# A change to a kernel

A Trainium2 kernel in raw Bass. Each change is traced through the code before it is run; then its result is given, and at the end why.

## The inputs

From the reference program:

~~~python
kernel_name = 'mk_recurrent_d1_jaxref_r4_8a3611'
~~~

The reference program's inputs, by name, type and shape:

~~~text
L0_attn_x: float32 [1, 4096, 256]
L0_attn_time_decay: float32 [256]
L0_attn_time_first: float32 [256]
L0_attn_time_mix_k: float32 [1, 1, 256]
L0_attn_time_mix_v: float32 [1, 1, 256]
L0_attn_time_mix_r: float32 [1, 1, 256]
L0_attn_Wk: float32 [256, 256]
L0_attn_Wv: float32 [256, 256]
L0_attn_Wr: float32 [256, 256]
L0_attn_Wo: float32 [256, 256]
L0_ffn_cn_w1: float32 [256, 256]
L0_ffn_cn_b1: float32 [256]
L0_ffn_cn_w2: float32 [256, 128]
L0_ffn_cn_b2: float32 [128]
L0_ffn_cn_w3: float32 [128, 64]
L0_ffn_cn_b3: float32 [64]
L0_ffn_cn_w4: float32 [64, 1]
L0_ffn_cn_b4: float32 [1]
L0_ffn_gc_w1: float32 [256, 128]
L0_ffn_gc_b1: float32 [128]
L0_ffn_gc_w2: float32 [128, 64]
L0_ffn_gc_b2: float32 [64]
L0_ffn_gc_w3: float32 [64, 1]
L0_ffn_gc_b3: float32 [1]
L0_ffn_adaptive_range: float32 [1]
~~~

## The kernel

This version passes the check below. Parts that the changes do not touch are left out, as marked.

~~~python
from contextlib import ExitStack
import concourse.bass as bass
from concourse import mybir
F32 = mybir.dt.float32
ALU = mybir.AluOpType
ACT = mybir.ActivationFunctionType
AX_X = mybir.AxisListType.X
P = 128
EXP_LN_SET = "natural_log_exp_and_others"
LN_EPS = 1e-5
NEG_INF = -1e38
BASE_COUPLING = 0.1
# ... lines 13 to 20 stand in the diff
    def __init__(self, tiles, base, reg=None):
        self.tiles, self.base, self.reg = tiles, base, reg
    def live(self, lag):
        return 0 <= self.base - lag < self.tiles
    def count(self, lag, per_tile, k=0):
        const = per_tile * (self.base - lag) + k
        if self.reg is None:
            return max(0, min(const, per_tile * self.tiles))
        assert const > 0
        return self.reg * per_tile + const
    def round(self, chain, per_round, k=0):
        const = per_round * (self.base - max(NET_LAG[chain], 0) + 1) + k
        return const if self.reg is None else self.reg * per_round + const
    def tile(self, lag):
        return self.base - lag if self.reg is None else self.reg + (self.base - lag)
def rwkv_coupled_ffn(nc, x, vec, wk_t, wv_t, wr_t, wo_t, cn_w1, cn_w2, cn_w3, cn_w4, gc_w1, gc_w2, gc_w3, out):
    T, C = x.shape
    M = C // P
    TN = 512
    NT = T // TN
    SUB = TN // P
# ... lines 42 to 48 stand in the diff
    with ExitStack() as ctx:
        def sb(name, *shape):
            return ctx.enter_context(nc.sbuf_tensor(name, [P, *shape], F32))
        def sem(name):
            return ctx.enter_context(nc.semaphore(name))
        vecs = sb("vecs", NVEC)
        w_kvr = sb("w_kvr", 3, M, C)
        w_o = sb("w_o", M, C)
        w_c1 = sb("w_c1", M, C)
        w_c2 = sb("w_c2", M, D2)
        w_c3 = sb("w_c3", D3)
        w_c4 = sb("w_c4", P)
        w_g1 = sb("w_g1", M, D2)
        w_g2 = sb("w_g2", D3)
        w_g3 = sb("w_g3", P)
        ident = sb("ident", P)
# ... lines 65 to 68 left out
        half_g3 = sb("half_g3", 1)
# ... lines 70 to 73 left out
        stats = sb("stats", NT, SUB, 6)
        meanvar = sb("meanvar", NT, SUB, 2)
        var_eps = sb("var_eps", NT, SUB)
        power = sb("power", SUB)
        rstd = sb("rstd", NT, SUB)
        shift = sb("shift", NT, SUB)
        tile_sums = sb("tile_sums", M, NT)
        ctx_sum = sb("ctx_sum", M)
        ctx_mean = sb("ctx_mean", M)
        g_h1 = sb("g_h1", 1)
        g_h2 = sb("g_h2", 1)
        g_tanh = sb("g_tanh", 1)
        xt = sb("xt", M, 1 + T)
        diff = sb("diff", M, TN)
        mixed = sb("mixed", 3, M, TN)
        kv = sb("kv", 2, M, TN)
        r_tanh = sb("r_tanh", M, TN)
        rel = sb("rel", M, TN)
        ex = sb("ex", 4, M, TN)
        STATE_Y, TOKEN_Y, STATE_W, TOKEN_W = range(4)
        opq = sb("opq", 3, M, 1 + TN)
        b2v = sb("b2v", M, TN)
        den = sb("den", M, TN)
# ... lines 97 to 106 stand in the diff
        state = [sb(f"state_{c}", M, TN) for c in range(CYCLES)]
        o_tanh = sb("o_tanh", SUB, C)
        gate = sb("gate", SUB, C)
        resid = sb("resid", SUB, C)
        XS = 4
        x_stage = ex[:, :, :, :].rearrange("p a m t -> p a (m t)").rearrange("p a (s c) -> p a s c", c=C)
# ... lines 113 to 118 stand in the diff
        s_wg = sem("global_weights_loaded")
        s_wt = sem("rwkv_weights_loaded")
        s_x = [sem(f"x_loaded_{i}") for i in range(XS)]
        s_zero = sem("ident_zeroed")
        s_ident = sem("ident_ready")
        s_init = sem("carries_ready")
        s_decay = sem("decay_ready")
        s_const = sem("constants_ready")
        s_power = sem("power_ready")
        s_stat = sem("stats_done")
        s_mv = sem("meanvar_done")
        s_ve = sem("variance_plus_eps_done")
        s_rstd = sem("rstd_done")
        s_shift = sem("shift_done")
        s_xn_v = sem("xn_vector_done")
# ... lines 134 to 136 left out
        s_xe = sem("xt_stored")
        s_sum = sem("context_summed")
        s_mean = sem("context_mean_done")
        s_gp = sem("global_layer_done")
        s_ga = sem("global_act_done")
        s_alpha = sem("alpha_ready")
        s_diff = sem("diff_done")
        s_mix = sem("mix_done")
        s_kvr = sem("kvr_done")
        s_kv = sem("kv_stored")
        s_r = sem("r_stored")
        s_rt = sem("r_tanh_done")
        s_o = sem("o_scanned")
        s_rel = sem("rel_done")
# ... lines 151 to 158 left out
        s_den = sem("den_done")
        s_bv = sem("bv_done")
        s_num = sem("num_done")
        s_numr = sem("num_times_r_done")
        s_carry = sem("carry_done")
        s_ln = sem("ln_done")
        s_rec = sem("rec_done")
        s_y = sem("y_done")
# ... lines 167 to 173 left out
        s_th = [sem(f"tanh_done_{c}") for c in range(CYCLES)]
# ... lines 175 to 178 left out
        s_ot = sem("o_tanh_done")
        s_gate = sem("gate_done")
        s_proj = sem("out_projected")
        s_z = sem("gated_done")
        s_xr = sem("residual_loaded")
        s_add = sem("sum_done")
        s_out = sem("out_stored")
        def run_slots(eng, slot_body):
            for j in range(LOOPS[0][0]):
                slot_body(Slot(NT, j))
            for first, end in LOOPS:
                with eng.Fori(0, end - first) as i:
                    slot_body(Slot(NT, first, i))
            for j in range(LOOPS[-1][1], SLOTS):
                slot_body(Slot(NT, j))
        def xt_cols(slot, lag, first=1):
            if slot.reg is None:
# ... lines 196 to 205 stand in the diff
        @block.sync
        def _(sp):
            def rows(w):
                return w.rearrange("(k p) n -> p k n", p=P)
            def load_x(g):
                if g >= XS:
                    sp.wait_ge(s_xn_v, g - XS + 1)
                    sp.wait_ge(s_xn_s, 2 * (g - XS + 1))
                    sp.wait_ge(s_xn_p, g - XS + 1)
                sp.dma_start(x_stage[:, g % XS, :, :], x_tiles[g]).then_inc(s_x[g % XS], 16)
            def load_w(dst, src, loaded):
                sp.dma_start(dst, src).then_inc(loaded, 16)
            load_x(0)
            sp.dma_start(vecs[:, :], vec).then_inc(s_vec, 16)
            load_x(1)
            load_w(w_c1[:, :, :], rows(cn_w1), s_wc)
            load_x(2)
            load_w(w_c2[:, :, :], rows(cn_w2), s_wc)
            load_x(3)
            load_w(w_c3[:, :], cn_w3, s_wc)
            load_w(w_c4[0:D3, :], cn_w4, s_wc)
            load_x(4)
            load_w(w_g1[:, :, :], rows(gc_w1), s_wg)
            load_w(w_g2[:, :], gc_w2, s_wg)
            load_w(w_g3[0:D3, :], gc_w3, s_wg)
            load_x(5)
            for i, w in enumerate((wk_t, wv_t, wr_t)):
                load_w(w_kvr[:, i, :, :], rows(w), s_wt)
            load_x(6)
            load_w(w_o[:, :, :], rows(wo_t), s_wt)
            load_x(7)
            def slot_body(s):
# ... lines 238 to 247 stand in the diff
            pool.wait_ge(s_zero, 1)
            nc.gpsimd.affine_select(out=ident[:, :], in_=ident[:, :], compare_op=ALU.not_equal, fill=1.0,
                                    base=0, pattern=[[-1, P]], channel_multiplier=1).then_inc(s_ident, 1)
            nc.gpsimd.memset(xt[:, :, 0:1], 0.0).then_inc(s_init, 1)
            nc.gpsimd.memset(opq[:, 0, :, 0:1], NEG_INF).then_inc(s_init, 1)
            nc.gpsimd.memset(opq[:, 1:3, :, 0:1], 0.0).then_inc(s_init, 1)
            pool.wait_ge(s_init, 3)
            nc.gpsimd.memset(power[:, :], -0.5).then_inc(s_power, 1)
            pool.wait_ge(s_power, 1)
            def inverse_std(g):
                pool.wait_ge(s_mv, SUB * (g + 1))
                nc.gpsimd.tensor_scalar(var_eps[:, g, :], meanvar[:, g, :, 1], 1.0, LN_EPS, ALU.mult,
# ... lines 260 to 265 stand in the diff
                    inverse_std(g + 1)
                pool.wait_ge(s_shift, g + 1)
                if g >= 2:
# ... lines 269 to 281 stand in the diff
                                            ALU.add).then_inc(s_add, 1)
            run_slots(pool, slot_body)
        @block.scalar
        def _(act):
            act.wait_ge(s_vec, 16)
            nc.scalar.activation(decay_pos[:, :], vecs[:, DECAY:DECAY + M], ACT.Exp).then_inc(s_decay, 1)
            act.wait_ge(s_const, 7)
            def gelu1(c, round_start):
                for m in range(M):
                    act.wait_ge(s_h1[c], round_start(c, M, m + 1))
                    nc.scalar.activation(h1[c][:, m, :], ps[:, 2 * c + m, :], ACT.Gelu,
                                         bias=vecs[:, CN_B1 + m:CN_B1 + m + 1]).then_inc(s_g1[c], 1)
            def gelu2(c, round_start):
                act.wait_ge(s_h2[c], round_start(c, 1, 1))
                nc.scalar.activation(h2[c][:, :], ps[:, 2 * c, :], ACT.Gelu,
                                     bias=vecs[:, CN_B2:CN_B2 + 1]).then_inc(s_g2[c], 1)
            def gelu3(c, round_start):
                act.wait_ge(s_h3[c], round_start(c, 1, 1))
                nc.scalar.activation(h3[c][0:D3, :], ps[0:D3, 2 * c + 1, :], ACT.Gelu,
                                     bias=vecs[0:D3, CN_B3:CN_B3 + 1]).then_inc(s_g3[c], 1)
            def tanh_logit(c, round_start, dst):
                act.wait_ge(s_lg[c], round_start(c, 1, 1))
                nc.scalar.activation(dst, ps[:, 2 * c, :], ACT.Tanh, scale=0.5,
                                     bias=half_b4[:, :]).then_inc(s_th[c], 1)
            def prologue_round(c, per_round, k):
                return k
            def normalise(g):
# ... lines 309 to 311 left out
                for k in range(SUB // 2, SUB):
                    nc.scalar.activation(xn_stage[:, g % 2, k, :], x_stage[:, g % XS, k, :], ACT.Identity,
                                         bias=shift[:, g, k:k + 1], scale=rstd[:, g, k:k + 1]
                                         ).then_inc(s_xn_s, 1)
            def store_xt(g):
                for m in range(M):
                    act.wait_ge(s_xt, M * g + m + 1)
                    nc.scalar.activation(xt[:, m, 1 + g * TN:1 + (g + 1) * TN], ps[:, KVR_BANK + m, :],
                                         ACT.Identity, accum_out=tile_sums[:, m, g:g + 1]).then_inc(s_xe, 1)
            nc.scalar.preload_act_table(ACT.Gelu)
            normalise(0)
            for g in range(NT):
                if g + 1 < NT:
                    normalise(g + 1)
# ... lines 326 to 343 stand in the diff
            def coupling(s, c):
                lag = max(NET_LAG[c], 0)
# ... lines 346 to 353 stand in the diff
                    act.wait_ge(s_mul[c], s.count(lag, 1))
# ... lines 355 to 381 stand in the diff
                    act.wait_ge(s_rel, s.count(WKV_LAG, 1, 1))
                    for m in range(M):
                        nc.scalar.activation(ex[:, STATE_Y, m, :], rel[:, m, :], ACT.Relu, scale=-1.0,
                                             bias=vecs[:, FIRST + m:FIRST + m + 1]).then_inc(s_relu, 1)
                        nc.scalar.activation(ex[:, TOKEN_Y, m, :], rel[:, m, :], ACT.Relu,
                                             bias=neg_first[:, m:m + 1]).then_inc(s_relu, 1)
                    for m in range(M):
                        act.wait_ge(s_kvr, s.count(WKV_LAG, 6, 2 * M + m + 1))
                        act.wait_ge(s_numr, s.count(WKV_LAG, 1))
                        nc.scalar.copy(r_tanh[:, m, :], ps[:, KVR_BANK + m, :]).then_inc(s_r, 1)
                    for i, (kind, scale) in enumerate(((STATE_W, 1.0), (TOKEN_W, -1.0))):
                        act.wait_ge(s_arg, s.count(WKV_LAG, 2 * M, M * (i + 1)))
                        nc.scalar.activation(ex[:, kind, :, :], ex[:, kind, :, :], ACT.Exp,
# ... lines 395 to 401 stand in the diff
                    nc.scalar.activation(r_tanh[:, :, :], r_tanh[:, :, :], ACT.Tanh, scale=0.5).then_inc(s_rt, 1)
                nets = [c for c in (2, 1, 0) if s.live(NET_LAG[c])]
                for c in (2, 0):
                    if c in nets:
                        gelu1(c, s.round)
                if o:
# ... lines 408 to 415 stand in the diff
                    for c in nets:
                        layer(c, s.round)
# ... lines 418 to 428 stand in the diff
        @block.vector
        def _(dve):
            V = nc.vector
            dve.wait_ge(s_vec, 16)
            V.tensor_scalar(neg_first[:, :], vecs[:, FIRST:FIRST + M], -1.0, None, ALU.mult).then_inc(s_const, 1)
            V.tensor_scalar(half_b4[:, :], vecs[:, CN_B4:CN_B4 + 1], 0.5, None, ALU.mult).then_inc(s_const, 1)
            V.tensor_scalar(half_g3[:, :], vecs[:, GC_B3:GC_B3 + 1], 0.5, None, ALU.mult).then_inc(s_const, 1)
            V.tensor_tensor(range_sign[:, :], vecs[:, RANGE:RANGE + 1], vecs[:, SIGN:SIGN + 1],
                            ALU.mult).then_inc(s_const, 1)
            V.tensor_scalar(base_sign[:, :], vecs[:, SIGN:SIGN + 1], BASE_COUPLING, None,
                            ALU.mult).then_inc(s_const, 1)
            dve.wait_ge(s_const, 4)
            V.tensor_scalar(beta[:, :], range_sign[:, :], 0.3, None, ALU.mult).then_inc(s_const, 1)
            dve.wait_ge(s_decay, 1)
            V.tensor_scalar(decay[:, :], decay_pos[:, :], -1.0, None, ALU.mult).then_inc(s_const, 1)
            def tile_stats(g):
                dve.wait_ge(s_x[g % XS], 16 * (g // XS + 1))
                for k in range(SUB):
                    V.bn_stats(stats[:, g, k, :], x_stage[:, g % XS, k, :]).then_inc(s_stat, 1)
                for k in range(SUB):
                    dve.wait_ge(s_stat, SUB * g + k + 1)
                    V.bn_aggr(meanvar[:, g, k, :], stats[:, g, k, :]).then_inc(s_mv, 1)
            def tile_shift(g):
# ... lines 452 to 457 stand in the diff
            for g in range(NT):
                if g + 2 < NT:
                    tile_stats(g + 2)
                if g + 1 < NT:
                    tile_shift(g + 1)
                if g >= 2:
# ... lines 464 to 469 stand in the diff
            V.tensor_reduce(ctx_sum[:, :], tile_sums[:, :, :], AX_X, ALU.add).then_inc(s_sum, 1)
            dve.wait_ge(s_sum, 1)
            V.tensor_scalar(ctx_mean[:, :], ctx_sum[:, :], 1.0 / T, None, ALU.mult).then_inc(s_mean, 1)
            dve.wait_ge(s_ga, 3)
            V.tensor_tensor(alpha[:, :], range_sign[:, :], g_tanh[:, :], ALU.mult).then_inc(s_alpha, 1)
            dve.wait_ge(s_alpha, 1)
            V.scalar_tensor_tensor(out=alpha[:, :], in0=alpha[:, :], scalar=0.7, in1=base_sign[:, :],
                                   op0=ALU.mult, op1=ALU.add).then_inc(s_alpha, 1)
            def update(s, c):
                lag = c
                if s.live(lag):
                    src = source(s, c, lag)
                    dve.wait_ge(s_cs[c], s.count(lag, 1, 1))
                    if c:
                        dve.wait_ge(s_st[c - 1], s.count(lag, M, M))
                    if c == 0 and s.live(OUT_LAG):
                        dve.wait_ge(s_st[2], s.count(OUT_LAG, M, M))
                    tu = turned[c % 2]
                    V.tensor_tensor(tu[:, :, :], coup[c][:, :].unsqueeze(1).to_broadcast([P, M, TN]), src,
                                    ALU.mult).then_inc(s_mul[c], 1)
                    dve.wait_ge(s_mul[c], s.count(lag, 1, 1))
                    if c + 1 < CYCLES:
                        dve.wait_ge(s_h1[c + 1], s.count(lag, M, M))
                        if s.live(lag + 1):
                            dve.wait_ge(s_st[c + 1], s.count(lag + 1, M, M))
                    else:
                        dve.wait_ge(s_tp, s.count(lag, 2))
                    V.tensor_tensor(state[c][:, 0, :], src[:, 0, :], tu[:, 1, :], ALU.add).then_inc(s_st[c], 1)
                    V.tensor_tensor(state[c][:, 1, :], src[:, 1, :], tu[:, 0, :],
# ... lines 499 to 505 stand in the diff
                    for m in range(M):
                        dve.wait_ge(s_kv, s.count(WKV_LAG, 2 * M, m + 1))
                        dve.wait_ge(s_carry, s.count(WKV_LAG, 1))
                        V.tensor_tensor_scan(opq[:, O, m, 1:1 + TN], decay[:, m:m + 1].to_broadcast([P, TN]),
                                             kv[:, 0, m, :], opq[:, O, m, 0:1], ALU.add, ALU.max).then_inc(s_o, 1)
                if wkv:
                    dve.wait_ge(s_o, s.count(WKV_LAG, M, M))
                    dve.wait_ge(s_relu, s.count(WKV_LAG, 2 * M))
                    V.tensor_tensor(rel[:, :, :], opq[:, O, :, 0:TN], kv[:, 0, :, :],
                                    ALU.subtract).then_inc(s_rel, 1)
                if wkv:
                    dve.wait_ge(s_rel, s.count(WKV_LAG, 1, 1))
                    for kind, op in ((STATE_W, ALU.min), (TOKEN_W, ALU.max)):
                        for m in range(M):
# ... lines 520 to 540 stand in the diff
                        dve.wait_ge(s_st[0], s.count(0, M, M))
                    dve.wait_ge(s_kv, s.count(WKV_LAG, 2 * M, 2 * M))
                    V.tensor_tensor(b2v[:, :, :], ex[:, TOKEN_W, :, :], kv[:, 1, :, :], ALU.mult).then_inc(s_b2v, 1)
                    for m in range(M):
                        V.tensor_tensor_scan(opq[:, Q, m, 1:1 + TN], ex[:, STATE_W, m, :], ex[:, TOKEN_W, m, :],
                                             opq[:, Q, m, 0:1], ALU.mult, ALU.add).then_inc(s_q, 1)
                    dve.wait_ge(s_b2v, s.count(WKV_LAG, 1, 1))
                    for m in range(M):
                        V.tensor_tensor_scan(opq[:, PN, m, 1:1 + TN], ex[:, STATE_W, m, :], b2v[:, m, :],
                                             opq[:, PN, m, 0:1], ALU.mult, ALU.add).then_inc(s_p, 1)
                if o:
                    dve.wait_ge(s_add, s.count(OUT_LAG, 1))
# ... lines 553 to 559 stand in the diff
                    dve.wait_ge(s_q, s.count(WKV_LAG, M, M))
                    dve.wait_ge(s_ln, s.count(WKV_LAG, 1))
# ... lines 562 to 569 stand in the diff
                    V.tensor_tensor(den[:, :, :], ex[:, TOKEN_Y, :, :], den[:, :, :], ALU.add).then_inc(s_den, 1)
                    V.tensor_tensor(b2v[:, :, :], ex[:, TOKEN_Y, :, :], kv[:, 1, :, :], ALU.mult).then_inc(s_bv, 1)
                    dve.wait_ge(s_ap, s.count(WKV_LAG, 1, 1))
# ... lines 573 to 587 stand in the diff
            mm = nc.tensor.matmul
            pe.wait_ge(s_ident, 1)
            def layer1(c, round_start, src, ready=None):
                if ready:
                    pe.wait_ge(*ready)
                pe.wait_ge(s_th[c], round_start(c, 1, 0))
                for m in range(M):
                    for k in range(M):
                        last = mm(ps[:, 2 * c + m, :], w_c1[:, k, m * P:(m + 1) * P], src[:, k, :],
                                  start=(k == 0), stop=(k == M - 1))
                    last.then_inc(s_h1[c], 1)
            def layer2(c, round_start):
                pe.wait_ge(s_g1[c], round_start(c, M, M))
                for k in range(M):
                    last = mm(ps[:, 2 * c, :], w_c2[:, k, :], h1[c][:, k, :], start=(k == 0), stop=(k == M - 1))
                last.then_inc(s_h2[c], 1)
            def layer3(c, round_start):
                pe.wait_ge(s_g2[c], round_start(c, 1, 1))
                mm(ps[0:D3, 2 * c + 1, :], w_c3[:, :], h2[c][:, :], start=True, stop=True).then_inc(s_h3[c], 1)
            def logits(c, round_start):
                pe.wait_ge(s_g3[c], round_start(c, 1, 1))
                mm(ps[:, 2 * c, :], w_c4[0:D3, :], h3[c][0:D3, :], start=True, stop=True).then_inc(s_lg[c], 1)
            def prologue_round(c, per_round, k):
                return k
            def prologue_net(step):
                for layer, t in PROLOGUE_NET.get(step, ()):
                    if layer == 0:
                        layer1(t, prologue_round, prologue_cols(t), (s_xe, M * (t + 1)))
                    else:
                        (layer2, layer3)[layer - 1](t, prologue_round)
            for g in range(NT):
                pe.wait_ge(s_xn_v, g + 1)
                pe.wait_ge(s_xn_p, g + 1)
                pe.wait_ge(s_xn_s, 2 * (g + 1))
                for m in range(M):
                    if g >= 1:
                        pe.wait_ge(s_xe, M * (g - 1) + m + 1)
                    for k in range(SUB):
                        last = nc.tensor.transpose(ps[:, KVR_BANK + m, k * P:(k + 1) * P],
                                                   xn_stage[:, g % 2, k, m * P:(m + 1) * P], ident[:, :])
                    last.then_inc(s_xt, 1)
# ... lines 629 to 677 stand in the diff
                    layer1(1, s.round, state[0], (s_st[0], s.count(0, M, M)))
                for c in nets:
                    layer2(c, s.round)
# ... lines 681 to 687 stand in the diff
                                          start=(m == 0), stop=(m == M - 1))
                        last.then_inc(s_proj, 1)
                for layer in (layer3, logits):
                    for c in nets:
                        layer(c, s.round)
            run_slots(pe, slot_body)
def kernel(**inputs):
    import numpy as np
    import concourse.bacc as bacc
    from concourse import mybir as _mybir
    from concourse.bass_utils import run_bass_kernel_spmd as run
    a = {k: np.asarray(v) for k, v in inputs.items()}
    x = a["L0_attn_x"]
    T, C = x.shape[1:]
    def chunks(v):
        return np.ascontiguousarray(v.reshape(-1, P).T)
    vec = np.zeros((P, NVEC), np.float32)
    vec[:, DECAY:DECAY + 2] = chunks(a["L0_attn_time_decay"])
    vec[:, FIRST:FIRST + 2] = chunks(a["L0_attn_time_first"])
    for i, n in enumerate("kvr"):
        vec[:, MIX + 2 * i:MIX + 2 * i + 2] = chunks(a[f"L0_attn_time_mix_{n}"])
# ... lines 709 to 717 left out
    vec[64:P, SIGN] = -1.0
    arrays = {
        "x": x.reshape(T, C), "vec": vec,
        "wk_t": a["L0_attn_Wk"].T, "wv_t": a["L0_attn_Wv"].T, "wr_t": a["L0_attn_Wr"].T, "wo_t": a["L0_attn_Wo"].T,
        "cn_w1": a["L0_ffn_cn_w1"], "cn_w2": a["L0_ffn_cn_w2"], "cn_w3": a["L0_ffn_cn_w3"],
        "cn_w4": np.repeat(a["L0_ffn_cn_w4"], P, axis=1),
        "gc_w1": a["L0_ffn_gc_w1"], "gc_w2": a["L0_ffn_gc_w2"],
        "gc_w3": np.repeat(a["L0_ffn_gc_w3"], P, axis=1),
# ... lines 726 to 730 left out
    out = nc.dram_tensor("out", (T, C), F32, kind="ExternalOutput").ap()
    rwkv_coupled_ffn(nc, *args, out)
    r = run(nc, [arrays], core_ids=[0])
    return r.results[0]["out"].reshape(1, T, C)
~~~

## The check

Each version is built for the chip and then run in the instruction-level simulator with its race detector on. The run must end, and the outputs must be finite and agree with the reference within bounds. A version can fail by a data race, a semaphore race, a deadlock, NaN or inf, wrong values, a read of memory that it has not written, or a refusal by the build. The simulator fills memory that was never written with NaN and refuses most reads of bytes that still belong to an earlier tile.

## Change 1, to the kernel above

~~~diff
--- before.py
+++ after.py
@@ -13,8 +13,11 @@
 CYCLES = 3
 AHEAD = CYCLES
 NET_LAG = (-AHEAD, 0, 1)
-WKV_LAG = 1
+MIX_LAG = -1
+WKV_LAG = 0
+Y_LAG = 1
 OUT_LAG = 2
+TANH_RING = AHEAD + 1
 DECAY, FIRST, MIX, CN_B1, CN_B2, CN_B3, CN_B4, GC_B1, GC_B2, GC_B3, RANGE, SIGN, NVEC = (
     0, 2, 4, 10, 12, 13, 14, 15, 16, 17, 18, 19, 20)
 class Slot:
@@ -42,7 +45,7 @@
     D2 = cn_w2.shape[1]
     D3 = cn_w3.shape[1]
     SLOTS = NT + OUT_LAG
-    LOOPS = ((OUT_LAG + 1, NT - AHEAD), (NT - AHEAD, NT))
+    LOOPS = ((OUT_LAG + 1, NT - AHEAD), (NT - AHEAD, NT + MIX_LAG))
     assert M == 2 and D2 == P and D3 == 64 and SUB * C == 2 * TN
     x_tiles = x.rearrange("(g s p) c -> g p s c", s=SUB, p=P)
     out_tiles = out.rearrange("(g s p) c -> g p s c", s=SUB, p=P)
@@ -97,10 +100,11 @@
         num = sb("num", M, TN)
         rec = sb("rec", M, TN)
         y = sb("y", M, TN)
+        num_r = sb("num_r", M, TN)
         h1 = [sb(f"h1_{c}", M, TN) for c in range(CYCLES)]
         h2 = [sb(f"h2_{c}", TN) for c in range(CYCLES)]
         h3 = [sb(f"h3_{c}", TN) for c in range(CYCLES)]
-        tanh_0 = sb("tanh_0", NT, TN)
+        tanh_0 = sb("tanh_0", TANH_RING, TN)
         tanh_c = [None] + [sb(f"tanh_{c}", TN) for c in range(1, CYCLES)]
         coup = [sb(f"coup_{c}", TN) for c in range(CYCLES)]
         turned = [b2v, sb("turned", M, TN)]
@@ -113,6 +117,7 @@
         xn_stage = kv[:, :, :, :].rearrange("p a m t -> p a (m t)").rearrange("p a (s c) -> p a s c", c=C)
         ps = ctx.enter_context(nc.psum_tensor("ps", [P, 8, TN], F32))
         KVR_BANK = 2 * CYCLES
+        GLOBAL_BANK = 2
         tok = ps[:, KVR_BANK:KVR_BANK + 2, :].rearrange("p b t -> p (b t)").rearrange("p (s c) -> p s c", c=C)
         s_vec = sem("vec_loaded")
         s_wc = sem("coupling_weights_loaded")
@@ -196,10 +201,20 @@
                 at = (slot.base - lag) * TN + first
                 return xt[:, :, at:at + TN]
             return xt[:, :, bass.ds(slot.reg * TN + ((slot.base - lag) * TN + first), TN)]
+        def tanh_of(s, lag):
+            if s.reg is None:
+                return tanh_0[:, s.tile(lag) % TANH_RING, :]
+            return tanh_0[:, :, :].rearrange("p r t -> p (r t)")[
+                :, bass.ds((s.tile(lag) % TANH_RING) * TN, TN)]
+        def turned_tile(s):
+            if s.live(NET_LAG[0]):
+                return tok
+            return ps[:, 0:2, :].rearrange("p b t -> p (b t)").rearrange("p (s c) -> p s c", c=C)
         def prologue_cols(t):
             return xt[:, :, 1 + t * TN:1 + (t + 1) * TN]
         def source(slot, cycle, lag):
             return xt_cols(slot, lag) if cycle == 0 else state[cycle - 1][:, :, :]
+        MIX_AFTER = 2
         PROLOGUE_NET = {1: [(0, 0)], 2: [(0, 1)], 3: [(0, 2)], 4: [(1, 0)], 5: [(1, 1)], 6: [(1, 2)],
                         7: [(2, 0), (2, 1), (2, 2)]}
         block = ctx.enter_context(nc.Block())
@@ -238,10 +253,16 @@
                 if s.live(OUT_LAG):
                     sp.wait_ge(s_out, s.count(OUT_LAG, 16))
                     sp.dma_start(resid[:, :, :], x_tiles[s.tile(OUT_LAG)]).then_inc(s_xr, 16)
-                    sp.wait_ge(s_add, s.count(OUT_LAG, 1, 1))
-                    sp.dma_start(out_tiles[s.tile(OUT_LAG)], resid[:, :, :]).then_inc(s_out, 16)
+                    if s.live(OUT_LAG - 1):
+                        sp.wait_ge(s_add, s.count(OUT_LAG, 1, 1))
+                        sp.dma_start(out_tiles[s.tile(OUT_LAG)], resid[:, :, :]).then_inc(s_out, 16)
+                    else:
+                        for h in range(2):
+                            sp.wait_ge(s_add, NT + h)
+                            sp.dma_start(out_tiles[NT - 1, :, 2 * h:2 * h + 2, :],
+                                         resid[:, 2 * h:2 * h + 2, :]).then_inc(s_out, 16)
             run_slots(sp, slot_body)
-            sp.wait_ge(s_out, 16 * NT)
+            sp.wait_ge(s_out, 16 * (NT + 1))
         @block.gpsimd
         def _(pool):
             nc.gpsimd.memset(ident[:, :], 0.0).then_inc(s_zero, 1)
@@ -260,6 +281,11 @@
                                         ALU.add).then_inc(s_ve, 1)
                 pool.wait_ge(s_ve, g + 1)
                 nc.gpsimd.tensor_tensor(rstd[:, g, :], var_eps[:, g, :], power[:, :], ALU.pow).then_inc(s_rstd, 1)
+            def difference(s):
+                if s.live(MIX_LAG):
+                    pool.wait_ge(s_mix, s.count(MIX_LAG, 3 * M))
+                    nc.gpsimd.tensor_tensor(diff[:, :, :], xt_cols(s, MIX_LAG), xt_cols(s, MIX_LAG, 0),
+                                            ALU.subtract).then_inc(s_diff, 1)
             inverse_std(0)
             for g in range(NT):
                 if g + 1 < NT:
@@ -269,13 +295,13 @@
                     pool.wait_ge(s_xt, M * (g - 1))
                 nc.gpsimd.tensor_scalar(xn_stage[:, g % 2, 1, :], x_stage[:, g % XS, 1, :], rstd[:, g, 1:2],
                                         shift[:, g, 1:2], ALU.mult, ALU.add).then_inc(s_xn_p, 1)
+                if g == MIX_AFTER:
+                    pool.wait_ge(s_xe, M)
+                    difference(Slot(NT, MIX_LAG))
             pool.wait_ge(s_xe, M * NT)
             def slot_body(s):
-                if s.live(0):
-                    pool.wait_ge(s_mix, s.count(0, 3 * M))
-                    nc.gpsimd.tensor_tensor(diff[:, :, :], xt_cols(s, 0), xt_cols(s, 0, 0),
-                                            ALU.subtract).then_inc(s_diff, 1)
-                if s.live(OUT_LAG):
+                difference(s)
+                if s.live(OUT_LAG) and s.live(OUT_LAG - 1):
                     pool.wait_ge(s_xr, s.count(OUT_LAG, 16, 16))
                     pool.wait_ge(s_z, s.count(OUT_LAG, 2, 2))
                     nc.gpsimd.tensor_tensor(resid[:, :, :], gate[:, :, :], resid[:, :, :],
@@ -326,18 +352,24 @@
                 store_xt(g)
                 for layer, t in PROLOGUE_NET.get(g, ()):
                     (gelu1, gelu2, gelu3)[layer](t, prologue_round)
+            def store_k(s, m):
+                act.wait_ge(s_kvr, s.count(WKV_LAG, 6, m + 1))
+                act.wait_ge(s_rel, s.count(WKV_LAG, 1))
+                nc.scalar.copy(kv[:, 0, m, :], ps[:, KVR_BANK + m, :]).then_inc(s_kv, 1)
             act.wait_ge(s_gp, 1)
-            nc.scalar.activation(g_h1[:, :], ps[:, KVR_BANK, 0:1], ACT.Gelu,
+            nc.scalar.activation(g_h1[:, :], ps[:, GLOBAL_BANK, 0:1], ACT.Gelu,
                                  bias=vecs[:, GC_B1:GC_B1 + 1]).then_inc(s_ga, 1)
             tanh_logit(0, prologue_round, tanh_0[:, 0, :])
             act.wait_ge(s_gp, 2)
-            nc.scalar.activation(g_h2[0:D3, :], ps[0:D3, KVR_BANK, 1:2], ACT.Gelu,
+            nc.scalar.activation(g_h2[0:D3, :], ps[0:D3, GLOBAL_BANK, 1:2], ACT.Gelu,
                                  bias=vecs[0:D3, GC_B2:GC_B2 + 1]).then_inc(s_ga, 1)
+            tanh_logit(2, prologue_round, tanh_0[:, 2, :])
+            act.wait_ge(s_gp, 3)
+            nc.scalar.activation(g_tanh[:, :], ps[:, GLOBAL_BANK, 2:3], ACT.Tanh, scale=0.5,
+                                 bias=half_g3[:, :]).then_inc(s_ga, 1)
+            store_k(Slot(NT, 0), 0)
+            store_k(Slot(NT, 0), 1)
             tanh_logit(1, prologue_round, tanh_0[:, 1, :])
-            act.wait_ge(s_gp, 3)
-            nc.scalar.activation(g_tanh[:, :], ps[:, KVR_BANK, 2:3], ACT.Tanh, scale=0.5,
-                                 bias=half_g3[:, :]).then_inc(s_ga, 1)
-            tanh_logit(2, prologue_round, tanh_0[:, 2, :])
             act.wait_ge(s_alpha, 2)
             for c in range(1, CYCLES):
                 act.wait_ge(s_th[c], 1)
@@ -346,8 +378,7 @@
                 if s.live(lag):
                     if c == 0:
                         act.wait_ge(s_th[0], max(1, s.base - AHEAD + 2) + (0 if s.reg is None else s.reg))
-                        th = tanh_0[:, s.tile(0), :] if s.reg is None else tanh_0[
-                            :, :, :].rearrange("p g t -> p (g t)")[:, bass.ds(s.reg * TN + s.base * TN, TN)]
+                        th = tanh_of(s, 0)
                     else:
                         act.wait_ge(s_th[c], s.round(c, 1, 1))
                         th = tanh_c[c][:, :]
@@ -355,27 +386,25 @@
                     nc.scalar.activation(coup[c][:, :], th, ACT.Identity, scale=beta[:, :],
                                          bias=alpha[:, :]).then_inc(s_cs[c], 1)
             def slot_body(s):
-                wkv, o = s.live(WKV_LAG), s.live(OUT_LAG)
-                if wkv:
+                wkv, yy, o = s.live(WKV_LAG), s.live(Y_LAG), s.live(OUT_LAG)
+                if wkv and s.base > 0:
                     for m in range(M):
-                        act.wait_ge(s_kvr, s.count(WKV_LAG, 6, m + 1))
-                        act.wait_ge(s_rel, s.count(WKV_LAG, 1))
-                        nc.scalar.copy(kv[:, 0, m, :], ps[:, KVR_BANK + m, :]).then_inc(s_kv, 1)
+                        store_k(s, m)
                 coupling(s, 0)
-                if wkv or o:
+                if wkv or yy:
                     nc.scalar.preload_act_table_set(EXP_LN_SET)
                 def store_v(m):
                     act.wait_ge(s_kvr, s.count(WKV_LAG, 6, M + m + 1))
                     act.wait_ge(s_bv, s.count(WKV_LAG, 1))
                     nc.scalar.copy(kv[:, 1, m, :], ps[:, KVR_BANK + m, :]).then_inc(s_kv, 1)
-                if o:
-                    act.wait_ge(s_den, s.count(OUT_LAG, 1, 1))
-                    act.wait_ge(s_y, s.count(OUT_LAG, 1))
+                if yy:
+                    act.wait_ge(s_den, s.count(Y_LAG, 1, 1))
+                    act.wait_ge(s_y, s.count(Y_LAG, 1))
                     nc.scalar.activation(rec[:, :, :], den[:, :, :], ACT.Ln).then_inc(s_ln, 1)
                 if wkv:
                     store_v(0)
-                if o:
-                    act.wait_ge(s_ln, s.count(OUT_LAG, 1, 1))
+                if yy:
+                    act.wait_ge(s_ln, s.count(Y_LAG, 1, 1))
                     nc.scalar.activation(rec[:, :, :], rec[:, :, :], ACT.Exp, scale=-1.0).then_inc(s_rec, 1)
                 if wkv:
                     store_v(1)
@@ -395,7 +424,7 @@
                                              scale=scale).then_inc(s_ex, 1)
                     act.wait_ge(s_relu, s.count(WKV_LAG, 2 * M, 2 * M))
                     nc.scalar.activation(ex[:, 0:2, :, :], ex[:, 0:2, :, :], ACT.Exp, scale=-1.0).then_inc(s_ex, 1)
-                if wkv or o:
+                if wkv or yy:
                     nc.scalar.preload_act_table(ACT.Gelu)
                 if wkv:
                     act.wait_ge(s_r, s.count(WKV_LAG, M, M))
@@ -408,8 +437,8 @@
                     for h in range(2):
                         act.wait_ge(s_tp, s.count(OUT_LAG, 2, h + 1))
                         act.wait_ge(s_gate, s.count(OUT_LAG, 2))
-                        nc.scalar.activation(o_tanh[:, 2 * h:2 * h + 2, :], tok[:, 2 * h:2 * h + 2, :], ACT.Tanh,
-                                             scale=0.5).then_inc(s_ot, 1)
+                        nc.scalar.activation(o_tanh[:, 2 * h:2 * h + 2, :], turned_tile(s)[:, 2 * h:2 * h + 2, :],
+                                             ACT.Tanh, scale=0.5).then_inc(s_ot, 1)
                 if 1 in nets:
                     gelu1(1, s.round)
                 for layer in (gelu2, gelu3):
@@ -418,11 +447,8 @@
                 for c in nets:
                     if c:
                         tanh_logit(c, s.round, tanh_c[c][:, :])
-                    elif s.reg is None:
-                        tanh_logit(0, s.round, tanh_0[:, s.tile(NET_LAG[0]), :])
                     else:
-                        tanh_logit(0, s.round, tanh_0[:, :, :].rearrange("p g t -> p (g t)")[
-                            :, bass.ds(s.reg * TN + (s.base + AHEAD) * TN, TN)])
+                        tanh_logit(0, s.round, tanh_of(s, NET_LAG[0]))
                 for c in (2, 1):
                     coupling(s, c)
             run_slots(act, slot_body)
@@ -452,6 +478,18 @@
                 dve.wait_ge(s_rstd, g + 1)
                 V.scalar_tensor_tensor(out=shift[:, g, :], in0=meanvar[:, g, :, 0], scalar=-1.0,
                                        in1=rstd[:, g, :], op0=ALU.mult, op1=ALU.mult).then_inc(s_shift, 1)
+            def mix(s):
+                if s.live(MIX_LAG):
+                    prev = xt_cols(s, MIX_LAG, 0)
+                    dve.wait_ge(s_diff, s.count(MIX_LAG, 1, 1))
+                    for w in range(3):
+                        dve.wait_ge(s_kvr, max(0, s.count(MIX_LAG, 6, 2 * w - 4)) if s.reg is None else
+                                    s.count(MIX_LAG, 6, 2 * w - 4))
+                        for m in range(M):
+                            V.scalar_tensor_tensor(out=mixed[:, w, m, :], in0=diff[:, m, :],
+                                                   scalar=vecs[:, MIX + M * w + m:MIX + M * w + m + 1],
+                                                   in1=prev[:, m, :], op0=ALU.mult, op1=ALU.add
+                                                   ).then_inc(s_mix, 1)
             tile_stats(0)
             tile_stats(1)
             tile_shift(0)
@@ -464,6 +502,8 @@
                     dve.wait_ge(s_xt, M * (g - 1))
                 V.tensor_scalar(xn_stage[:, g % 2, 0, :], x_stage[:, g % XS, 0, :], meanvar[:, g, 0, 0:1],
                                 rstd[:, g, 0:1], ALU.subtract, ALU.mult).then_inc(s_xn_v, 1)
+                if g == MIX_AFTER:
+                    mix(Slot(NT, MIX_LAG))
             dve.wait_ge(s_wt, 16 * 4)
             V.tensor_scalar(w_o[:, :, :], w_o[:, :, :], 0.25, None, ALU.mult).then_inc(s_const, 1)
             dve.wait_ge(s_xe, M * NT)
@@ -499,7 +539,7 @@
                                     ALU.subtract).then_inc(s_st[c], 1)
             O, PN, Q = 0, 1, 2
             def slot_body(s):
-                wkv, o = s.live(WKV_LAG), s.live(OUT_LAG)
+                wkv, yy, o = s.live(WKV_LAG), s.live(Y_LAG), s.live(OUT_LAG)
                 update(s, 2)
                 update(s, 1)
                 if wkv:
@@ -520,21 +560,7 @@
                             V.tensor_scalar(ex[:, kind, m, :], rel[:, m, :], decay[:, m:m + 1], 0.0, ALU.add,
                                             op).then_inc(s_arg, 1)
                 update(s, 0)
-                if s.live(0):
-                    prev = xt_cols(s, 0, 0)
-                    dve.wait_ge(s_diff, s.count(0, 1, 1))
-                    dve.wait_ge(s_kvr, s.count(0, 6))
-                    for w in range(3):
-                        for m in range(M):
-                            V.scalar_tensor_tensor(out=mixed[:, w, m, :], in0=diff[:, m, :],
-                                                   scalar=vecs[:, MIX + M * w + m:MIX + M * w + m + 1],
-                                                   in1=prev[:, m, :], op0=ALU.mult, op1=ALU.add
-                                                   ).then_inc(s_mix, 1)
-                if o:
-                    dve.wait_ge(s_rec, s.count(OUT_LAG, 1, 1))
-                    dve.wait_ge(s_numr, s.count(OUT_LAG, 1, 1))
-                    dve.wait_ge(s_proj, s.count(OUT_LAG, 2))
-                    V.tensor_tensor(y[:, :, :], num[:, :, :], rec[:, :, :], ALU.mult).then_inc(s_y, 1)
+                mix(s)
                 if wkv:
                     dve.wait_ge(s_ex, s.count(WKV_LAG, 3, 2))
                     if s.live(0):
@@ -553,7 +579,7 @@
                     for h in range(2):
                         dve.wait_ge(s_ot, s.count(OUT_LAG, 2, h + 1))
                         V.scalar_tensor_tensor(out=gate[:, 2 * h:2 * h + 2, :], in0=o_tanh[:, 2 * h:2 * h + 2, :],
-                                               scalar=1.0, in1=tok[:, 2 * h:2 * h + 2, :], op0=ALU.add,
+                                               scalar=1.0, in1=turned_tile(s)[:, 2 * h:2 * h + 2, :], op0=ALU.add,
                                                op1=ALU.mult).then_inc(s_gate, 1)
                 if wkv:
                     dve.wait_ge(s_ex, s.count(WKV_LAG, 3, 3))
@@ -562,8 +588,7 @@
                     V.tensor_tensor(den[:, :, :], ex[:, STATE_Y, :, :], opq[:, Q, :, 0:TN],
                                     ALU.mult).then_inc(s_aq, 1)
                     dve.wait_ge(s_p, s.count(WKV_LAG, M, M))
-                    if o:
-                        dve.wait_ge(s_y, s.count(OUT_LAG, 1, 1))
+                    dve.wait_ge(s_numr, s.count(WKV_LAG, 1))
                     V.tensor_tensor(num[:, :, :], ex[:, STATE_Y, :, :], opq[:, PN, :, 0:TN],
                                     ALU.mult).then_inc(s_ap, 1)
                     dve.wait_ge(s_aq, s.count(WKV_LAG, 1, 1))
@@ -573,15 +598,29 @@
                     V.tensor_copy(opq[:, :, :, 0:1], opq[:, :, :, TN:TN + 1]).then_inc(s_carry, 1)
                     dve.wait_ge(s_bv, s.count(WKV_LAG, 1, 1))
                     V.tensor_tensor(num[:, :, :], num[:, :, :], b2v[:, :, :], ALU.add).then_inc(s_num, 1)
+                if yy:
+                    dve.wait_ge(s_rec, s.count(Y_LAG, 1, 1))
+                    dve.wait_ge(s_numr, s.count(Y_LAG, 1, 1))
+                    dve.wait_ge(s_proj, s.count(Y_LAG, 2))
+                    V.tensor_tensor(y[:, :, :], num_r[:, :, :], rec[:, :, :], ALU.mult).then_inc(s_y, 1)
+                if wkv:
                     dve.wait_ge(s_num, s.count(WKV_LAG, 1, 1))
                     dve.wait_ge(s_rt, s.count(WKV_LAG, 1, 1))
-                    V.scalar_tensor_tensor(out=num[:, :, :], in0=r_tanh[:, :, :], scalar=1.0, in1=num[:, :, :],
+                    if yy:
+                        dve.wait_ge(s_y, s.count(Y_LAG, 1, 1))
+                    V.scalar_tensor_tensor(out=num_r[:, :, :], in0=r_tanh[:, :, :], scalar=1.0, in1=num[:, :, :],
                                            op0=ALU.add, op1=ALU.mult).then_inc(s_numr, 1)
                 if o:
                     for h in range(2):
                         dve.wait_ge(s_proj, s.count(OUT_LAG, 2, h + 1))
                         V.tensor_tensor(gate[:, 2 * h:2 * h + 2, :], tok[:, 2 * h:2 * h + 2, :],
                                         gate[:, 2 * h:2 * h + 2, :], ALU.mult).then_inc(s_z, 1)
+                    if not s.live(OUT_LAG - 1):
+                        dve.wait_ge(s_xr, 16 * NT)
+                        for h in range(2):
+                            dve.wait_ge(s_z, 2 * (NT - 1) + h + 1)
+                            V.tensor_tensor(resid[:, 2 * h:2 * h + 2, :], gate[:, 2 * h:2 * h + 2, :],
+                                            resid[:, 2 * h:2 * h + 2, :], ALU.add).then_inc(s_add, 1)
             run_slots(dve, slot_body)
         @block.tensor
         def _(pe):
@@ -629,49 +668,59 @@
                 if g == 0:
                     pe.wait_ge(s_wc, 16 * 4)
                 prologue_net(g)
+            def project(s, w, m):
+                pe.wait_ge(s_mix, s.count(WKV_LAG, 3 * M, M * (w + 1)))
+                if w == 0:
+                    pe.wait_ge(s_z, s.count(OUT_LAG, 2))
+                else:
+                    pe.wait_ge(s_kv, s.count(WKV_LAG, 2 * M, M * (w - 1) + m + 1))
+                for k in range(M):
+                    last = mm(ps[:, KVR_BANK + m, :], w_kvr[:, w, k, m * P:(m + 1) * P],
+                              mixed[:, w, k, :], start=(k == 0), stop=(k == M - 1))
+                last.then_inc(s_kvr, 1)
             pe.wait_ge(s_wg, 16 * 3)
+            pe.wait_ge(s_wt, 16 * 4)
+            pe.wait_ge(s_xe, M * NT)
+            logits(0, prologue_round)
             pe.wait_ge(s_mean, 1)
             for m in range(M):
-                last = mm(ps[:, KVR_BANK, 0:1], w_g1[:, m, :], ctx_mean[:, m:m + 1], start=(m == 0), stop=(m == 1))
+                last = mm(ps[:, GLOBAL_BANK, 0:1], w_g1[:, m, :], ctx_mean[:, m:m + 1], start=(m == 0),
+                          stop=(m == 1))
             last.then_inc(s_gp, 1)
-            logits(0, prologue_round)
+            logits(2, prologue_round)
             pe.wait_ge(s_ga, 1)
-            mm(ps[0:D3, KVR_BANK, 1:2], w_g2[:, :], g_h1[:, :], start=True, stop=True).then_inc(s_gp, 1)
+            mm(ps[0:D3, GLOBAL_BANK, 1:2], w_g2[:, :], g_h1[:, :], start=True, stop=True).then_inc(s_gp, 1)
+            project(Slot(NT, 0), 0, 0)
+            pe.wait_ge(s_ga, 2)
+            mm(ps[:, GLOBAL_BANK, 2:3], w_g3[0:D3, :], g_h2[0:D3, :], start=True, stop=True).then_inc(s_gp, 1)
+            project(Slot(NT, 0), 0, 1)
+            pe.wait_ge(s_ga, 3)
             logits(1, prologue_round)
-            pe.wait_ge(s_ga, 2)
-            mm(ps[:, KVR_BANK, 2:3], w_g3[0:D3, :], g_h2[0:D3, :], start=True, stop=True).then_inc(s_gp, 1)
-            logits(2, prologue_round)
-            pe.wait_ge(s_wt, 16 * 4)
             pe.wait_ge(s_const, 8)
-            def project_kvr(s):
-                if s.live(WKV_LAG):
-                    for w in range(3):
-                        pe.wait_ge(s_mix, s.count(WKV_LAG, 3 * M, M * (w + 1)))
-                        for m in range(M):
-                            if w == 0:
-                                pe.wait_ge(s_z, s.count(OUT_LAG, 2))
-                            else:
-                                pe.wait_ge(s_kv, s.count(WKV_LAG, 2 * M, M * (w - 1) + m + 1))
-                            for k in range(M):
-                                last = mm(ps[:, KVR_BANK + m, :], w_kvr[:, w, k, m * P:(m + 1) * P],
-                                          mixed[:, w, k, :], start=(k == 0), stop=(k == M - 1))
-                            last.then_inc(s_kvr, 1)
             def slot_body(s):
                 o = s.live(OUT_LAG)
                 nets = [c for c in (2, 1, 0) if s.live(NET_LAG[c])]
-                project_kvr(s)
+                if s.live(WKV_LAG):
+                    for w in range(3):
+                        for m in range(M):
+                            if s.base > 0 or w > 0:
+                                project(s, w, m)
                 if 2 in nets:
                     layer1(2, s.round, state[1], (s_st[1], s.count(1, M, M)))
                 if 0 in nets:
                     layer1(0, s.round, xt_cols(s, NET_LAG[0]))
                 if o:
                     pe.wait_ge(s_st[2], s.count(OUT_LAG, M, M))
+                    if not s.live(NET_LAG[0]):
+                        pe.wait_ge(s_th[0], NT - AHEAD + 1)
                     for h in range(2):
-                        pe.wait_ge(s_r, s.count(WKV_LAG, M, h + 1))
-                        pe.wait_ge(s_z, s.count(OUT_LAG, 2))
+                        if s.live(NET_LAG[0]):
+                            pe.wait_ge(s_r, s.count(WKV_LAG, M, h + 1))
+                            pe.wait_ge(s_z, s.count(OUT_LAG, 2))
+                        pe.wait_ge(s_gate, s.count(OUT_LAG, 2))
                         for k in (2 * h, 2 * h + 1):
                             for m in range(M):
-                                last = nc.tensor.transpose(tok[:, k, m * P:(m + 1) * P],
+                                last = nc.tensor.transpose(turned_tile(s)[:, k, m * P:(m + 1) * P],
                                                            state[2][:, m, k * P:(k + 1) * P], ident[:, :])
                         last.then_inc(s_tp, 1)
                 if 1 in nets:
@@ -681,7 +730,11 @@
                 if o:
                     pe.wait_ge(s_y, s.count(OUT_LAG, 1, 1))
                     for h in range(2):
-                        pe.wait_ge(s_gate, s.count(OUT_LAG, 2, h + 1))
+                        if s.live(NET_LAG[0]):
+                            pe.wait_ge(s_gate, s.count(OUT_LAG, 2, h + 1))
+                        else:
+                            pe.wait_ge(s_r, s.count(WKV_LAG, M, h + 1))
+                            pe.wait_ge(s_z, s.count(OUT_LAG, 2))
                         for k in (2 * h, 2 * h + 1):
                             for m in range(M):
                                 last = mm(tok[:, k, :], y[:, m, k * P:(k + 1) * P], w_o[:, m, :],
~~~

### Trace

1. Hunks in order:
   - Lags: MIX −1, WKV 0, Y 1, OUT 2. `TANH_RING` is 4.
   - `LOOPS` becomes (3, NT−3), (NT−3, NT−1).
   - `num_r` is added and `tanh_0` becomes a 4-slot ring.
   - `GLOBAL_BANK` is 2, replacing bank 6. `tanh_of` and `turned_tile` (banks 6–7, or 0–1) are new.
   - SP: the last tile is stored in two halves, and the final `s_out` target is 16(NT+1).
   - Pool: `difference` runs early at g == 2, and the last `s_add` leaves Pool.
   - ACT: `store_k` is hoisted for tile 0, the prologue tanh order is 0, 2, 1, and Ln/Exp use `Y_LAG`.
   - DVE: `mix` is early with per-w waits, `y` follows `s_num`, and the last tile's adds are new.
   - PE: `project`, the global net in bank 2, and transposes into `turned_tile`.

2. Loop ranges. First loop: base 3, so tile(−3) = reg+6, whose last value is NT−4+3 = NT−1. Second loop: base NT−3, where `live(-3)` gives NT and is false; `MIX_LAG` reaches tiles NT−2 and NT−1. Slots NT−1, NT and NT+1 are unrolled. Every branch therefore has one truth value over each loop. `s.count` asserts a positive constant; the smallest new one is 6·4−4 = 20.

3. Does early mixing read unwritten bytes? `Slot(NT, -1)` with lag −1 is tile 0, columns 0..512. Pool's `s_init >= 3` covers column 0 and `s_xe >= M` covers both halves of tile 0. DVE waits `s_diff >= 1`. At that point ACT needs only `normalise(0)`, `normalise(1)` and `store_xt(0)`, and none of them needs Pool past g = 2. No cycle forms. `mixed` and `diff` are separate tensors, not the `ex`/`kv` aliases.

4. Can `mix` overwrite `mixed` under PE? For tile 1 the waits are 6−4 = 2, 4, 6 on `s_kvr`: K, V and R of tile 0 respectively, each after its two m groups. For tile 0 they clamp to 0. The last wait sits in slot t on DVE, while R of tile t waits `s_kv` at 4t+3 and 4t+4, which are ACT's `store_v`. Those need `s_kvr`, the old `s_bv`, and Ln on the previous tile's `den`; nothing later than `mix` on DVE. It closes.

5. Bank 2 in the prologue. Chain 1's layer 2 used bank 2; layer 3 of step 7 waits `s_g2[1]`, so its reader is done before the global matmul. Column 1 waits `s_ga` 1, column 2 waits 2, and `logits(1)` waits 3. PE and ACT are thus never in that bank together. ACT's order g_h1, tanh 0, g_h2, tanh 2, g_tanh, K0, K1, tanh 1 matches PE's order gp1, logits 2, gp2, K0, gp3, K1, logits 1. K0 needs only `s_mix >= 2`, `s_wt` and `s_xe`, so gp3 is reachable.

6. Does `store_k` before slot 0 damage `xn_stage`, which is `kv`? It waits `s_kvr`, behind PE's transposes; the Trainium skill's TensorE page says matmuls start and complete in program order, so those reads are finished. In slot 0, `s.base > 0` skips both duplicates, and V m=0 waits `s_kv >= 1`.

7. Bank 6 between slots 0 and 1: for the bank, K of tile 1 waits only `s_z >= 0`. Is R of tile 0 read first? ACT waits `s_r` at M before Tanh and before `gelu1`; PE's `layer2` in slot 0 waits `s_g1`, so PE is past the copy. Closed by `pe.wait_ge(s_g1[c], ...)`.

8. Tanh ring. Slot t reads tile t and later writes tile t+3, a different residue mod 4. Tile t−1's residue is the one overwritten, by the same engine after its read in the previous slot, a read that slot t's `s_mul[0]` wait covers through `s_cs[0]`. For t = 3 the wait is `s_th[0] >= 2`: prologue 1 plus slot 0's increment. Tiles 1 and 2 have the explicit `s_th[1]`, `s_th[2]` waits. The dynamic offset peaks at 1536+512 = 2048, the exact size. Whether the register expression accepts `%` is not printed.

9. Y chain in slot t. Ln of tile t−1 waits `s_den >= t` and `s_y >= t-1`, the old `rec` reader. New `den` waits `s_ln >= t`. `num` waits `s_numr >= t`, its old reader. `y` waits `s_rec`, `s_numr` at t and `s_proj >= 2(t-1)`, the projection of tile t−2 in this same slot. Is that a cycle? That projection needs `s_y >= t-1` (previous slot), gates (earlier on DVE) and layers 1–2, which need `s_st[0]`, also earlier on DVE. No. `num_r` is then overwritten after `s_y >= t`. In slot 0 there is no yy and no old content. ACT's R copy into `r_tanh` waits `s_numr`.

10. Banks 0–1 for the turn. From base NT−3 chain 0 is idle. Total `s_th[0]` is 1 + (NT−3) = NT−2, equal to `NT - AHEAD + 1`, so its last PSUM reader has finished. Each next turn waits `s_gate` for all earlier halves, and `s_gate` follows `s_ot`, so ACT has read too. Halves are separate banks. The projection still goes to `tok`, after `s_r` and `s_z`; with chain 0 live it waits `s_gate` for the half instead.

11. Last tile, slot NT+1. Pool made NT−1 increments of `s_add`; DVE waits for NT−1 before gating, so its two increments follow. SP waits NT, then NT+1. DVE waits `s_xr >= 16*NT` and each `s_z`. `s_out` totals 16(NT−1)+32 = 16(NT+1); only the full total is awaited with both stores in flight. The Trainium skill's DMA page warns about intermediate values of a shared semaphore; none is used here.

12. Space and operands. `num_r` adds 4 KiB per partition; `tanh_0` shrinks from NT·2 KiB to 8 KiB, and NT is at least 8 because `load_x(7)` exists. Net growth is not positive. Pool's new `diff` call stays in SBUF, and the new DVE adds read SBUF only.

13. No failing access emerged. The riskiest is the turn into banks 0–1, closed by `pe.wait_ge(s_th[0], NT - AHEAD + 1)` together with the `s_gate` wait; next is `num_r`, closed by `s_y`. Remaining doubt lies in the modulo on a register expression and the left-out lines. The forecast is a pass.

Verdict before the run: it passes the check (chance of passing: 83 in 100).

### Result

The version failed with a data race.

~~~text
RaceCondition: Single-core race (core 0)
READ(gate) without proper synchronization with prior op WRITE(gate) which is DVE instruction #393, but this READ is only synchronized with DVE instructions through #392.
Prior Instruction I-1830 : DVE TensorScalarPtr wait:S[o_tanh_done]>=13 out=[dt.float32@gate_set:[[1024, 128], [1, 512]]] in=[dt.float32@o_tanh_set:[[1024, 128], [1, 512]], 1, dt.float32@ps_set:[[4096, 128], [1, 512]]] op0=AluOpType.add reverse0=False op1=AluOpType.mult reverse1=False apply_transpose=False is_tensor_scalar_addr=False is_scalar_tensor_tensor=True is_tensor_tensor_scan=False negate_second_output=False  update:S[gate_done]++1
Current Instruction I-1838 : DVE TensorTensor wait:S[out_projected]>=13 out=[dt.float32@gate_set:[[1024, 128], [1, 512]]] in=[dt.float32@ps_set+3072:[[4096, 128], [1, 512]], dt.float32@gate_set:[[1024, 128], [1, 512]]] op=AluOpType.mult  update:S[gated_done]++1
~~~

## Trying a fix

The READ is I-1838, the DVE multiply of `gate` that increments `s_z`; it waits `s_proj` 13. The unsynchronised WRITE is DVE #393, I-1830, the first-half gate write that waits `s_ot` 13. Both 13s equal 2·6+1: tile 6, h = 0. DVE never waited for `s_gate` itself; the old PE `s_gate` wait before projection carried that ordering through `s_proj`. The change keeps it only under `if s.live(NET_LAG[0])`. The drain branch waits `s_r` and `s_z`, neither of which covers this write. While `wkv` is live, later DVE self-waits such as `s_num` still cover it. Tile 6 belongs to slot 8, where they have stopped; tile 7 has the same gap. The repair needs each half's `s_gate` count before its multiply; placing it in DVE serves both halves and every slot without holding PE's projection.

~~~diff
--- before.py
+++ after.py
@@ -614,4 +614,5 @@
                     for h in range(2):
                         dve.wait_ge(s_proj, s.count(OUT_LAG, 2, h + 1))
+                        dve.wait_ge(s_gate, s.count(OUT_LAG, 2, h + 1))
                         V.tensor_tensor(gate[:, 2 * h:2 * h + 2, :], tok[:, 2 * h:2 * h + 2, :],
                                         gate[:, 2 * h:2 * h + 2, :], ALU.mult).then_inc(s_z, 1)
~~~

For tile 6 the waits are 13 and 14, for tile 7 they are 15 and 16. Both gate writes precede them in DVE order, so no deadlock arises, and the second half's increment follows the first's on one engine, so counting stays sound. No space is added. The projection writes banks 6 and 7 while the drain gate reads banks 0 and 1. The last tile's split adds and stores have not been exercised yet, which leaves some risk. Chance of passing: 88 in 100.

The patched version passed the check.

The pass confirms that the `s_gate` wait closes the reported race and that slots NT and NT+1, with the split adds and stores of the last tile, then run clean; the patched version was not run on a chip. It cures the fault. Where chain 0 is live the wait asks for what PE's own `s_gate` wait already gives. No cross-engine overlap or part of the change is given up, and no other printed place needs mending.

## Why change 1 failed

The rule, from the message and the Trainium skill's VectorE page: a DVE read of bytes that DVE wrote needs a wait that covers the write, or an explicit drain. Before the change, PE's unconditional `s_gate` wait gave it through `s_proj`. Chip harm is unclear: the page measured stale same-engine reads without a semaphore, but one intervening DVE op removed them, and here the other gate half stands between, with `y` too in slot NT.

The trace in hindsight. Step 10 saw the fact and passed over it: "with chain 0 live it waits `s_gate` for the half instead." It asked only whether the banks were free and assumed that the removed wait guarded nothing else.

Following the multiply's `s_proj` back through the else branch in slots NT and NT+1 would have shown no `s_gate` for that tile. Step 9 lists the gates among what the projection needs; that is false once chain 0 is dead. Step 11 checked `s_add`, `s_xr` and `s_z` for the last tile, but not the `gate` operand of the multiply that raises `s_z`. Step 13's closing list leaves it out.

Step 2's "smallest new one" is also wrong, without bearing on the failure: at base 3 the new `s.count(Y_LAG, 1)` has the constant 2, which is still positive.

To carry over. When a change makes another engine's wait conditional, list every reader that relied on that wait through a later semaphore, same-engine reads included, and retrace them in the drain slots where other waits have gone dead.
